# A change to a kernel

A Trainium2 kernel in raw Bass. Each change is traced through the code before it is run; then its result is given, and at the end why.

## The inputs

From the reference program:

~~~python
kernel_name = 'mk_adaln_ffn_d1_seqx_r2_3c370b'
_drawn_inputs = setup_inputs
def setup_inputs(seed: int=0):
    np.random.seed(seed)
    _w = jnp.asarray
    def _rec_inputs():
        import jax
        import jax.numpy as jnp
        _rk = jax.random.key(seed)
        x = -0.0003929 + 0.9999 * jax.random.normal(jax.random.fold_in(_rk, 1), (128, 128, 512), jnp.float32)
        _lenS = 128 - jax.random.randint(jax.random.fold_in(_rk, 7), (128,), 0, max(1, 128 // 4) + 1, jnp.int32)
        _lenS2 = 128 - jax.random.randint(jax.random.fold_in(_rk, 8), (128,), 0, max(1, 128 // 4) + 1, jnp.int32)
        itok_B_0_63 = jax.random.randint(jax.random.fold_in(_rk, 11), (128,), 0, 64, jnp.int32)
        return (x, itok_B_0_63)
    x, itok_B_0_63 = _rec_inputs()
    def _L0_cond_setup():
        import jax, jax.numpy as jnp
        import numpy as np
        NUM_CATEGORIES = 64
        INPUT_DIM = 512
        HIDDEN_DIM = 512
        B = 128
        S = 64
        key = jax.random.key(seed)
        kx, kc, kw = jax.random.split(key, 3)
        x = jax.random.normal(kx, (B, S, INPUT_DIM), dtype=jnp.float32)
        cat_ids = jax.random.randint(kc, (B,), 0, NUM_CATEGORIES, dtype=jnp.int32)
        W = 0.02 * jax.random.normal(kw, (NUM_CATEGORIES, INPUT_DIM, HIDDEN_DIM), dtype=jnp.float32)
        b = jnp.zeros((NUM_CATEGORIES, HIDDEN_DIM), dtype=jnp.float32)
        return {'x': x, 'cat_ids': cat_ids, 'W': W, 'b': b}
    _L0_cond_all = _L0_cond_setup()
    _L0_cond_in = {k: v for k, v in _L0_cond_all.items() if k in ('W', 'b')}
    del _L0_cond_all
    def _L0_ffn_setup():
        import jax, jax.numpy as jnp
        import numpy as np
        EPS = 1e-08
        key = jax.random.key(seed)
        kx, kw = jax.random.split(key)
        x = jax.random.normal(kx, (8, 2048, 512), dtype=jnp.float32)
        weight = jax.random.normal(kw, (512, 512), dtype=jnp.float32) * (1.0 / np.sqrt(512))
        return {'x': x, 'weight': weight}
    _L0_ffn_all = _L0_ffn_setup()
    _L0_ffn_in = {k: v for k, v in _L0_ffn_all.items() if k in ('weight',)}
    del _L0_ffn_all
    return {'x': x, 'itok_B_0_63': itok_B_0_63, 'L0_cond_W': _L0_cond_in['W'], 'L0_cond_b': _L0_cond_in['b'], 'L0_ffn_weight': _L0_ffn_in['weight']}
def setup_inputs(seed=0):
    import zlib
    import numpy as np
    out = dict(_drawn_inputs(seed))
    spreads = {'L0_cond_b': (0.0, 0.1)}
    factors = {}
    for name, (base, spread) in spreads.items():
        noise = np.random.default_rng([zlib.crc32(name.encode()), seed]).standard_normal(out[name].shape)
        drawn = base * np.exp(spread * noise) if base else spread * noise
        out[name] = jnp.asarray(drawn.astype(out[name].dtype))
    for name, factor in factors.items():
        out[name] = (out[name] * factor).astype(out[name].dtype)
    return out
~~~

## The kernel

This version passes the check below. Parts that the changes do not touch are left out, as marked.

~~~python
import concourse.bass as bass
from concourse import mybir
from contextlib import ExitStack
F32 = mybir.dt.float32
F32R = mybir.dt.float32r
BF16 = mybir.dt.bfloat16
I32 = mybir.dt.int32
I16 = mybir.dt.int16
ALU = mybir.AluOpType
ACT = mybir.ActivationFunctionType
AX = mybir.AxisListType
P = 128
EPS = 1e-8
LEVELS = 127.0
HALF_OFFSET = 2.0**14
ROUNDER = 1.5 * 2.0**23 + HALF_OFFSET
NEW, W_OFFSET, BIAS_OFFSET, CATEGORY, XT_ELEMENT, ROWS_ELEMENT, OUT_ELEMENT, COLUMNS = 0, 1, 2, 3, 4, 5, 6, 8
SEED_OFFSET, HI_NEW, HI_OFFSET, HI_COLUMNS = 0, 1, 2, 4
CAT_COLUMNS = 4
def adaln_ffn(nc, x, x_t, itok, cond_w, cond_b, ffn_t, out):
    B, S, D = x.shape
    C, _, W_FREE = cond_w.shape
    H = cond_b.shape[1]
    O = ffn_t.shape[1] // (H // P)
    KD, KH = D // P, H // P
    assert B == P and S == P and O == D and W_FREE == KD * H
    U = 8
    W_RING, BIAS_RING, XT_RING, Q_RING, STAT_RING = 4, 8, 4, 4, 4
    COND_BANKS, PS_RING = 4, 2
    LO_AHEAD, HI_AHEAD, W_AHEAD, XT_AHEAD, ROWS_AHEAD = 3, 4, 6, 5, 1
    X_AHEAD, SEED_AHEAD, T_BEHIND, Y_BEHIND, STORE_BEHIND = 2, 3, 2, 3, 4
    PIECES = 2
    PIECE = W_FREE // PIECES
    BUSY = 12
    ctx = ExitStack()
    with ctx:
        def sb(name, shape, dt=F32):
            return ctx.enter_context(nc.sbuf_tensor("sb_" + name, shape, dt))
        def sem(name):
            return ctx.enter_context(nc.semaphore(name))
        w_raw = sb("w_raw", [P, W_RING * W_FREE])
        w_hi = sb("w_hi", [P, W_RING * W_FREE], F32R)
        w_lo = sb("w_lo", [P, W_RING * W_FREE], F32R)
        bias = sb("bias", [P, BIAS_RING * H])
        x_rows = sb("x_rows", [P, U, D])
        xT_raw = sb("xT_raw", [P, XT_RING, D])
        xT_hi = sb("xT_hi", [P, XT_RING, D], F32R)
        xT_lo = sb("xT_lo", [P, XT_RING, D], F32R)
        a_rounded = sb("a_rounded", [P, Q_RING, H])
        aT = sb("aT", [P, Q_RING, H], BF16)
# ... lines 51 to 54 left out
        ident = sb("ident", [P, P])
        ident_bf = sb("ident_bf", [P, P], BF16)
        ones = sb("ones", [P, P])
        zeros = sb("zeros", [P, H], BF16)
        rounder = sb("rounder", [P, 1])
        free_index = sb("free_index", [P, P])
        part_index = sb("part_index", [P, 1])
        cat_row_i = sb("cat_row_i", [P, B], I32)
        cat_col_i = sb("cat_col_i", [P, 1], I32)
        cat_row = sb("cat_row", [P, B])
        cat_col = sb("cat_col", [P, 1])
# ... lines 66 to 73 stand in the diff
        later_cat = sb("later_cat", [P, B], BF16)
        place = sb("place", [P, B], BF16)
        cat_col_bf = sb("cat_col_bf", [P, 1], BF16)
        part_index_bf = sb("part_index_bf", [P, 1], BF16)
        n_cats_below = sb("n_cats_below", [P, 1], I32)
        slots = sb("slots", [P, 2], I32)
        w_offset_col = sb("w_offset_col", [P, 1], BF16)
        bias_offset_col = sb("bias_offset_col", [P, 1], BF16)
        table = sb("table", [1, B + W_AHEAD + STORE_BEHIND, COLUMNS], I32)
        act_table = sb("act_table", [1, B + HI_AHEAD, HI_COLUMNS], I32)
        ffn_raw = sb("ffn_raw", [P, KH * O])
        ffn_abs = sb("ffn_abs", [P, KH * O], BF16)
        ffn_sum = sb("ffn_sum", [P, 1])
# ... lines 87 to 92 left out
        marks = sb("marks", [P, 1])
        def ps(name, dt=F32, n=512):
            return ctx.enter_context(nc.psum_tensor("ps_" + name, [P, n], dt))
        cond_ps = [ps(f"cond{n}") for n in range(COND_BANKS)]
        y_ps = [ps(f"y{n}") for n in range(PS_RING)]
        aT_ps = [ps(f"aT{n}", BF16, 1024) for n in range(PS_RING)]
        cat_row_loaded = sem("cat_row_loaded")
        cat_col_loaded = sem("cat_col_loaded")
        ffn_loaded = sem("ffn_loaded")
        w0_loaded = [sem(f"w0_loaded{k}") for k in range(KD)]
        bias0_loaded = sem("bias0_loaded")
        xT_loaded = [sem(f"xT_loaded{n}") for n in range(XT_RING)]
        rows_loaded = [sem(f"rows_loaded{n}") for n in range(U)]
        w_loaded = [sem(f"w_loaded{n}") for n in range(U)]
# ... lines 107 to 113 stand in the diff
        ffn_sum_mm_done = sem("ffn_sum_mm_done")
        ffn_scaled = sem("ffn_scaled")
# ... lines 116 to 121 stand in the diff
        elements_mm_done = sem("elements_mm_done")
        table_mm_done = sem("table_mm_done")
        banks_opened = sem("banks_opened")
        w0_hi_done = sem("w0_hi_done")
        w0_lo_done = sem("w0_lo_done")
        x_taken = sem("x_taken")
        absmax_taken = sem("absmax_taken")
        x_hi_done = sem("x_hi_done")
        x_lo_done = sem("x_lo_done")
        w_hi_done = sem("w_hi_done")
        w_lo_done = sem("w_lo_done")
        bias_seeded = sem("bias_seeded")
# ... lines 134 to 144 left out
        def row_of(eng, step, first, n):
            _, values = nc.values_load_multi_w_load_instructions(
                table[0:1, bass.ds(step, 1), first:first + n].rearrange("a s c -> a (s c)"),
                engines=[eng.engine], skip_runtime_bounds_check_because=
                "the table's entries are clamped or ranks among 128 when it is computed")
            return values
        def bounded(eng, value, most):
            return nc.s_assert_within(value, 0, most, skip_runtime_bounds_check_because=
                                      "the table's entries are clamped categories, ranks and slots")
        def w_slot(eng, step):
            new, offset = row_of(eng, step, NEW, 2)
            return bounded(eng, new, 1), bounded(eng, offset, (W_RING - 1) * W_FREE)
        def over_steps(eng, body):
            for u in range(U):
                body(0, u, True, False)
            with eng.Fori(1, B // U - 1) as group:
# ... lines 161 to 163 left out
            for u in range(U):
                body(B - U, u, False, True)
        def xT_landed(step, n):
            return (step - n) * (16 // XT_RING) + 16
        def rows_landed(step, n):
            return (step - n) * (16 // U) + 16
        def w_landed(step, n):
# ... lines 171 to 179 stand in the diff
                             x_rows[:, n, :]).then_inc(stored[n], 16)
            def load_xT(element, n):
                sp.dma_start(xT_raw[:, n, :],
                             x_t[bass.ds(element, 1), :, :].rearrange("a p f -> (a p) f")).then_inc(xT_loaded[n], 16)
            def load_rows(element, n):
                sp.dma_start(x_rows[:, n, :],
                             x[bass.ds(element, 1), :, :].rearrange("a s d -> (a s) d")).then_inc(rows_loaded[n], 16)
            def load_w(new, w_offset, bias_offset, category, n, freed):
                new = bounded(sp, new, 1)
                w_offset = bounded(sp, w_offset, (W_RING - 1) * W_FREE)
                bias_offset = bounded(sp, bias_offset, (BIAS_RING - 1) * H)
                category = bounded(sp, category, C - 1)
                with sp.If(new > 0):
                    if freed is not None:
                        sp.wait_ge(w_lo_done, freed)
                    sp.dma_start(w_raw[:, bass.ds(w_offset, W_FREE)],
                                 cond_w[bass.ds(category, 1), :, :].rearrange("c p f -> (c p) f"),
                                 ).then_inc(w_loaded[n], 16)
                    sp.dma_start(bias[:, bass.ds(bias_offset, H)],
                                 cond_b[bass.ds(category, 1), :].to_broadcast([P, H])).then_inc(w_loaded[n], 16)
# ... lines 200 to 234 stand in the diff
                row = row_of(sp, r + W_AHEAD, NEW, OUT_ELEMENT + 1)
                if not first or u >= STORE_BEHIND:
                    store(bounded(sp, row[OUT_ELEMENT], B - 1), r - STORE_BEHIND, (u - STORE_BEHIND) % U)
                if not last or u + XT_AHEAD < U:
                    sp.wait_ge(x_lo_done, r + XT_AHEAD - XT_RING + 1)
                    load_xT(bounded(sp, row[XT_ELEMENT], B - 1), (u + XT_AHEAD) % XT_RING)
                if not last or u + ROWS_AHEAD < U:
                    n = (u + ROWS_AHEAD) % U
                    if not first or u + ROWS_AHEAD >= U:
                        sp.wait_ge(stored[n], rows_landed(r + ROWS_AHEAD - U, n))
                    load_rows(bounded(sp, row[ROWS_ELEMENT], B - 1), n)
                if not last or u + W_AHEAD < U:
                    load_w(*row[0:4], (u + W_AHEAD) % U, (r + W_AHEAD - W_RING) * PIECES)
            over_steps(sp, body)
            for u in range(U - STORE_BEHIND, U):
                (element,) = row_of(sp, B - U + u + STORE_BEHIND + W_AHEAD, OUT_ELEMENT, 1)
                store(bounded(sp, element, B - 1), B - U + u, u)
            for n in range(U):
# ... lines 253 to 271 stand in the diff
                pool.sem_inc(x_taken, 1)
                pool.tensor_copy(xT_hi[:, m, :], xT_raw[:, m, :]).then_inc(x_hi_done, 1)
# ... lines 274 to 280 stand in the diff
                if not last or u + X_AHEAD < U:
                    if not first or u + X_AHEAD >= XT_RING:
                        pool.wait_ge(cond_mm_done, r + X_AHEAD - XT_RING + 1)
                    split_x(r + X_AHEAD, (u + X_AHEAD) % U)
                s = u % STAT_RING
                if first and u == 0:
                    pool.wait_ge(ffn_scaled, 1)
                pool.wait_ge(absmax_done, r + 1)
                pool.sem_inc(absmax_taken, 1)
                pool.tensor_scalar(y_scale[:, s:s + 1], absmax[:, s:s + 1], EPS, w_step[:, 0:1],
                                   ALU.add, ALU.mult).then_inc(y_scale_done, 1)
            over_steps(pool, body)
        @block.scalar
        def _(act):
            def act_row(step):
                _, (bias_offset, new, offset) = nc.values_load_multi_w_load_instructions(
                    act_table[0:1, bass.ds(step, 1), 0:HI_OFFSET + 1].rearrange("a s c -> a (s c)"),
                    engines=[act.engine], skip_runtime_bounds_check_because=
                    "the table's entries are flags, and places in rings, when it is computed")
                return (bounded(act, bias_offset, (BIAS_RING - 1) * H), bounded(act, new, 1),
                        bounded(act, offset, (W_RING - 1) * W_FREE))
            def seed(bias_offset, n):
                act.activation(cond_ps[n % COND_BANKS][:, :], bias[:, bass.ds(bias_offset, H)],
                               ACT.Copy).then_inc(bias_seeded, 1)
            def split_high(new, offset, step, n):
                with act.If(new > 0):
                    act.wait_ge(w_loaded[n], w_landed(step, n))
                    for piece in range(PIECES):
                        at = offset + piece * PIECE
                        act.activation(w_hi[:, bass.ds(at, PIECE)], w_raw[:, bass.ds(at, PIECE)],
                                       ACT.Copy).then_inc(w_hi_done, 1)
                with act.Else():
# ... lines 313 to 349 stand in the diff
                    act.wait_ge(y_mm_done, step - Q_RING + 1)
                act.activation(aT[:, n % Q_RING, :], aT_ps[n % PS_RING][:, 0:H].bitcast(I16), ACT.Copy,
                               bias=-HALF_OFFSET).then_inc(aT_moved, 1)
            def body(r0, u, first, last):
                r = r0 + u
                if not last or u + SEED_AHEAD < U:
# ... lines 356 to 363 stand in the diff
                if not first or u >= T_BEHIND:
                    move(r - T_BEHIND, (u - T_BEHIND) % U, first)
                if not first or u >= Q_RING:
                    act.wait_ge(aT_done, r - Q_RING + 1)
                act.wait_ge(a_inv_done, r + 1)
                act.activation(a_rounded[:, u % Q_RING, :], cond_ps[u % COND_BANKS][:, :], ACT.Identity,
                               bias=rounder[:, 0:1], scale=a_inv[:, u % STAT_RING:u % STAT_RING + 1]).then_inc(a_rounded_done, 1)
                if last and u == U - 1:
                    for n in range(U - T_BEHIND, U):
                        move(B - U + n, n, False)
                if not last or u + HI_AHEAD < U:
                    split_high(new, offset, r + HI_AHEAD, (u + HI_AHEAD) % U)
            over_steps(act, body)
        @block.vector
        def _(dve):
            begun = [0]
            def begin(instruction):
                begun[0] += 1
# ... lines 382 to 433 stand in the diff
                        at = offset + piece * PIECE
                        dve.wait_ge(w_hi_done, (step - 1) * PIECES + piece + 1)
                        dve.tensor_tensor(w_lo[:, bass.ds(at, PIECE)], w_raw[:, bass.ds(at, PIECE)],
                                          w_hi[:, bass.ds(at, PIECE)].bitcast(F32), ALU.subtract).then_inc(w_lo_done, 1)
                with dve.Else():
                    if type(step) is not int or step > 1:
                        dve.wait_ge(w_lo_done, (step - 1) * PIECES)
                    dve.sem_inc(w_lo_done, PIECES)
            dve.wait_ge(table_done, 1)
            for step in range(1, LO_AHEAD):
                new, offset = w_slot(dve, step)
                split_low(new, offset, step)
            def ternary_begin():
                dve.wait_ge(ffn_sum_mm_done, 1)
                begin(dve.tensor_scalar(w_scale[:, :], y_ps[0][:, 8:9], 1.0 / (O * H), EPS, ALU.mult, ALU.add))
                done()
                begin(dve.tensor_scalar(half_up[:, :], w_scale[:, :], 0.5, None, ALU.mult))
                begin(dve.tensor_scalar(half_down[:, :], w_scale[:, :], -0.5, None, ALU.mult))
                dve.tensor_scalar(w_step[:, :], w_scale[:, :], 1.0 / LEVELS, None, ALU.mult).then_inc(ffn_scaled, 1)
                done()
                dve.tensor_scalar(ffn_minus[:, :], ffn_raw[:, :], half_down[:, 0:1], None,
                                  ALU.is_lt).then_inc(ffn_minus_done, 1)
            def ternary_end():
                dve.wait_ge(ffn_minus_done, 1)
                dve.scalar_tensor_tensor(ffnT[:, :, :].rearrange("p k o -> p (k o)"), ffn_raw[:, :], half_up[:, 0:1],
                                         ffn_minus[:, :], ALU.is_gt, ALU.subtract).then_inc(ffn_ternary, 1)
            def result(step, n):
                s = n % STAT_RING
                dve.wait_ge(y_mm_done, step + 1)
                dve.wait_ge(y_scale_done, step + 1)
                dve.wait_ge(rows_loaded[n], rows_landed(step, n))
                dve.scalar_tensor_tensor(x_rows[:, n, :], y_ps[n % PS_RING][:, :], y_scale[:, s:s + 1],
                                         x_rows[:, n, :], ALU.mult, ALU.add).then_inc(y_done, 1)
            def body(r0, u, first, last):
                r = r0 + u
                s = u % STAT_RING
# ... lines 470 to 475 stand in the diff
                dve.tensor_scalar(a_step[:, s:s + 1], absmax[:, s:s + 1], EPS, 1.0 / LEVELS,
                                  ALU.add, ALU.mult).then_inc(a_step_done, 1)
                dve.wait_ge(a_step_done, r + 1)
                dve.reciprocal(a_inv[:, s:s + 1], a_step[:, s:s + 1]).then_inc(a_inv_done, 1)
                if first and u == 0:
                    ternary_begin()
                elif first and u == 1:
                    ternary_end()
                elif not first or u >= Y_BEHIND:
                    result(r - Y_BEHIND, (u - Y_BEHIND) % U)
                if not last or u + LO_AHEAD < U:
                    split_low(new, offset, r + LO_AHEAD)
            over_steps(dve, body)
            for u in range(U - Y_BEHIND, U):
                result(B - U + u, u)
        @block.tensor
        def _(pe):
# ... lines 493 to 522 stand in the diff
                    pe.wait_ge(ffn_ternary, 1)
                if not first or n >= PS_RING:
                    pe.wait_ge(y_done, step - PS_RING + 1)
                for k in range(KH):
                    last_mm = pe.matmul(y_ps[n % PS_RING][:, :], aT[:, n % Q_RING, k * P:(k + 1) * P],
                                        ffnT[:, k, :], start=(k == 0), stop=(k == KH - 1))
# ... lines 529 to 534 stand in the diff
                for k in range(KH):
                    last_t = pe.transpose(aT_ps[n % PS_RING][:, k * P:(k + 1) * P],
                                          low[:, k * P:(k + 1) * P, 0], ident_bf[:, :])
# ... lines 538 to 551 stand in the diff
                    x_lo_k = xT_lo[:, n, k * P:(k + 1) * P]
# ... lines 553 to 562 stand in the diff
                    second_product(r - Y_BEHIND, (u - Y_BEHIND) % U, first)
                if last and u == U - 1:
                    a_transpose(r - 1, u - 1, False)
                    second_product(r - 2, u - 2, False)
                    second_product(r - 1, u - 1, False)
                    a_transpose(r, u, False)
                    second_product(r, u, False)
            over_steps(pe, body)
def kernel(x, itok_B_0_63, L0_cond_W, L0_cond_b, L0_ffn_weight):
# ... lines 572 to 576 left out
    B, S, D = x.shape
    C, _, H = w.shape
    O = ffn.shape[0]
    x_t = x.reshape(B, S, D // P, P).transpose(0, 3, 2, 1).reshape(B, P, D // P * S)
    w_rows = w.reshape(C, D // P, P, H).transpose(0, 2, 1, 3).reshape(C, P, D // P * H)
    ffn_rows = ffn.T.reshape(H // P, P, O).transpose(1, 0, 2).reshape(P, H // P * O)
    arrays, args = {}, []
    given = {"x": x, "x_t": x_t, "itok": itok_B_0_63, "cond_w": w_rows, "cond_b": L0_cond_b, "ffn_t": ffn_rows}
# ... lines 585 to 591 left out
~~~

## The check

Each version is built for the chip and then run in the instruction-level simulator with its race detector on. The run must end, and the outputs must be finite and agree with the reference within bounds. A version can fail by a data race, a semaphore race, a deadlock, NaN or inf, wrong values, a read of memory that it has not written, or a refusal by the build. The simulator fills memory that was never written with NaN and refuses most reads of bytes that still belong to an earlier tile.

## Change 1, to the kernel above

~~~diff
--- before.py
+++ after.py
@@ -66,8 +66,15 @@
         key_row = sb("key_row", [P, B])
         key_col = sb("key_col", [P, 1])
         key_below = sb("key_below", [P, B])
+        key_base = sb("key_base", [P, B])
+        key_ahead = sb("key_ahead", [P, B])
+        key_own = sb("key_own", [P, B])
         cat_below = sb("cat_below", [P, B])
-        first_ids = sb("first_ids", [1, 3], I32)
+        cat_start = sb("cat_start", [P, 1])
+        first_cat_i = sb("first_cat_i", [1, 1], I32)
+        first_cat = sb("first_cat", [1, 1], I32)
+        next_key = sb("next_key", [1, 1], I32)
+        next_element = sb("next_element", [1, 1], I32)
         n_below = sb("n_below", [P, 1])
         rank = sb("rank", [P, 1])
         is_first = sb("is_first", [P, 1], BF16)
@@ -107,7 +114,12 @@
         stored = [sem(f"stored{n}") for n in range(U)]
         consts_done = sem("consts_done")
         start_dve = sem("start_dve")
+        first_cat_loaded = sem("first_cat_loaded")
         first_there = sem("first_there")
+        next_there = sem("next_there")
+        firsts_there = sem("firsts_there")
+        bias0_added = sem("bias0_added")
+        w0_lo_pool_done = sem("w0_lo_pool_done")
         placed = sem("placed")
         offsets_there = sem("offsets_there")
         ffn_summed = sem("ffn_summed")
@@ -116,6 +128,7 @@
         ffn_minus_done = sem("ffn_minus_done")
         ffn_ternary = sem("ffn_ternary")
         table_done = sem("table_done")
+        ident_there = sem("ident_there")
         act_table_done = sem("act_table_done")
         elements_done = sem("elements_done")
         counts_mm_done = sem("counts_mm_done")
@@ -171,9 +184,10 @@
             return (step - n) * (32 // U) + (0 if n == 0 else 32)
         @block.sync
         def _(sp):
+            sp.dma_start(first_cat_i[:, :], itok[0:1].rearrange("(a b) -> a b", a=1)).then_inc(first_cat_loaded, 16)
             sp.dma_start(cat_row_i[:, :], itok.rearrange("(a b) -> a b", a=1).to_broadcast([P, B])).then_inc(cat_row_loaded, 16)
+            sp.dma_start(xT_raw[:, 0, :], x_t[0, :, :]).then_inc(xT_loaded[0], 16)
             sp.dma_start(cat_col_i[:, :], itok.rearrange("(p a) -> p a", a=1)).then_inc(cat_col_loaded, 16)
-            sp.dma_start(ffn_raw[:, :], ffn_t[:, :]).then_inc(ffn_loaded, 16)
             def store(element, step, n):
                 sp.wait_ge(y_done, step + 1)
                 sp.dma_start(out[bass.ds(element, 1), :, :].rearrange("a s o -> (a s) o"),
@@ -200,35 +214,37 @@
                 with sp.Else():
                     sp.sem_inc(w_loaded[n], 32)
             sp.wait_ge(first_there, 1)
-            _, (category, _, element) = nc.values_load_multi_w_load_instructions(
-                first_ids[0:1, 0:3], engines=[sp.engine], skip_runtime_bounds_check_because=
-                "a clamped category, and an element among 128")
-            element = bounded(sp, element, B - 1)
+            _, (category,) = nc.values_load_multi_w_load_instructions(
+                first_cat[0:1, 0:1], engines=[sp.engine], skip_runtime_bounds_check_because="a clamped category")
             category = bounded(sp, category, C - 1)
-            load_xT(element, 0)
             for k in range(KD):
                 sp.dma_start(w_raw[:, k * H:(k + 1) * H],
                              cond_w[bass.ds(category, 1), :, k * H:(k + 1) * H].rearrange("c p f -> (c p) f"),
                              ).then_inc(w0_loaded[k], 16)
-                if k == 0:
-                    sp.dma_start(bias[:, 0:H], cond_b[bass.ds(category, 1), :].to_broadcast([P, H])
-                                 ).then_inc(bias0_loaded, 16)
-            load_rows(element, 0)
-            sp.wait_ge(elements_done, 3)
-            sp.wait_ge(table_done, 1)
+            sp.wait_ge(next_there, 1)
+            _, (element,) = nc.values_load_multi_w_load_instructions(
+                next_element[0:1, 0:1], engines=[sp.engine], skip_runtime_bounds_check_because="an element among 128")
+            load_xT(bounded(sp, element, B - 1), 1)
+            sp.dma_start(bias[:, 0:H], cond_b[bass.ds(category, 1), :].to_broadcast([P, H])).then_inc(bias0_loaded, 16)
+            sp.dma_start(ffn_raw[:, :], ffn_t[:, :]).then_inc(ffn_loaded, 16)
+            sp.dma_start(x_rows[:, 0, :], x[0, :, :]).then_inc(rows_loaded[0], 16)
             def xT_of(row):
                 (element,) = row_of(sp, row, XT_ELEMENT, 1)
                 return bounded(sp, element, B - 1)
-            for step in range(1, XT_AHEAD):
+            sp.wait_ge(elements_done, 3)
+            for step in range(2, XT_RING):
+                load_xT(xT_of(step + W_AHEAD - XT_AHEAD), step)
+            sp.wait_ge(table_done, 1)
+            for step in range(1, W_RING):
+                load_w(*row_of(sp, step, NEW, 4), step, None)
+            for step in range(XT_RING, XT_AHEAD):
                 element = xT_of(step + W_AHEAD - XT_AHEAD)
-                if step >= XT_RING:
-                    sp.wait_ge(x_lo_done, step - XT_RING + 1)
+                sp.wait_ge(x_lo_done, step - XT_RING + 1)
                 load_xT(element, step % XT_RING)
-                if step < W_RING:
-                    load_w(*row_of(sp, step, NEW, 4), step, None)
             for step in range(W_RING, W_AHEAD):
                 if step == W_RING:
-                    sp.wait_ge(w0_lo_done, KD)
+                    sp.wait_ge(w0_lo_done, KD // 2)
+                    sp.wait_ge(w0_lo_pool_done, KD // 2)
                 load_w(*row_of(sp, step, NEW, 4), step, None if step == W_RING else PIECES * (step - W_RING))
             def body(r0, u, first, last):
                 r = r0 + u
@@ -253,19 +269,19 @@
                 sp.wait_ge(stored[n], 16 * (B // U))
         @block.gpsimd
         def _(pool):
-            pool.memset(ident[:, :], 1.0).then_inc(consts_done, 1)
-            pool.memset(ones[:, :], 1.0).then_inc(consts_done, 1)
-            pool.memset(rounder[:, :], ROUNDER).then_inc(consts_done, 1)
+            pool.memset(zeros[:, :], 0.0).then_inc(consts_done, 1)
             pool.iota(free_index[:, :], [[1, P]], base=0, channel_multiplier=0,
                       allow_small_or_imprecise_dtypes=True).then_inc(consts_done, 1)
             pool.iota(part_index[:, :], [[1, 1]], base=0, channel_multiplier=1,
                       allow_small_or_imprecise_dtypes=True).then_inc(consts_done, 1)
-            pool.memset(zeros[:, :], 0.0).then_inc(consts_done, 1)
+            pool.memset(ident[:, :], 1.0).then_inc(consts_done, 1)
+            pool.wait_ge(consts_done, 4)
+            pool.affine_select(out=ident[:, :], in_=ident[:, :], compare_op=ALU.is_equal, fill=0.0,
+                               base=0, pattern=[[-1, P]], channel_multiplier=1).then_inc(consts_done, 1)
+            pool.memset(rounder[:, :], ROUNDER).then_inc(consts_done, 1)
             pool.memset(table[:, :, :], 0).then_inc(consts_done, 1)
             pool.memset(act_table[:, :, :], 0).then_inc(consts_done, 1)
-            pool.wait_ge(consts_done, 8)
-            pool.affine_select(out=ident[:, :], in_=ident[:, :], compare_op=ALU.is_equal, fill=0.0,
-                               base=0, pattern=[[-1, P]], channel_multiplier=1).then_inc(consts_done, 1)
+            pool.memset(ones[:, :], 1.0).then_inc(consts_done, 1)
             def split_x(step, n):
                 m = n % XT_RING
                 pool.wait_ge(xT_loaded[m], xT_landed(step, m))
@@ -274,7 +290,12 @@
                 pool.wait_ge(x_hi_done, step + 1)
                 pool.tensor_tensor(xT_lo[:, m, :], xT_raw[:, m, :], xT_hi[:, m, :].bitcast(F32),
                                    ALU.subtract).then_inc(x_lo_done, 1)
-            for step in range(X_AHEAD):
+            split_x(0, 0)
+            for k in range(0, KD, 2):
+                pool.wait_ge(w0_hi_done, k + 1)
+                pool.tensor_tensor(w_lo[:, k * H:(k + 1) * H], w_raw[:, k * H:(k + 1) * H],
+                                   w_hi[:, k * H:(k + 1) * H].bitcast(F32), ALU.subtract).then_inc(w0_lo_pool_done, 1)
+            for step in range(1, X_AHEAD):
                 split_x(step, step)
             def body(r0, u, first, last):
                 r = r0 + u
@@ -313,37 +334,42 @@
                     if type(step) is not int or step > 1:
                         act.wait_ge(w_hi_done, (step - 1) * PIECES)
                     act.sem_inc(w_hi_done, PIECES)
-            act.wait_ge(consts_done, 3)
-            act.activation(marks[:, 0:1], rounder[:, :], ACT.Abs)
+            act.wait_ge(consts_done, 1)
+            act.activation(marks[:, 0:1], zeros[:, 0:1], ACT.Abs)
+            def w0_high(k):
+                act.wait_ge(w0_loaded[k], 16)
+                act.activation(w_hi[:, k * H:(k + 1) * H], w_raw[:, k * H:(k + 1) * H],
+                               ACT.Copy).then_inc(w0_hi_done, 1)
+            w0_high(0)
+            w0_high(1)
+            act.wait_ge(consts_done, 8)
             act.wait_ge(elements_mm_done, 1)
             for column, behind in ((XT_ELEMENT, W_AHEAD - XT_AHEAD), (ROWS_ELEMENT, W_AHEAD - ROWS_AHEAD),
                                    (OUT_ELEMENT, W_AHEAD + STORE_BEHIND)):
                 act.activation(table[:, behind:behind + B, column], y_ps[1][0:1, 0:B],
                                ACT.Copy).then_inc(elements_done, 1)
+            for k in range(2, KD):
+                w0_high(k)
+            act.wait_ge(table_done, 1)
+            for step in range(1, SEED_AHEAD):
+                (bias_offset,) = row_of(act, step, BIAS_OFFSET, 1)
+                bias_offset = bounded(act, bias_offset, (BIAS_RING - 1) * H)
+                act.wait_ge(w_loaded[step], 32)
+                if step == 1:
+                    act.wait_ge(banks_opened, COND_BANKS - 2)
+                    act.wait_ge(bias0_loaded, 16)
+                seed(bias_offset, step)
+            act.activation(act_table[:, HI_AHEAD - SEED_AHEAD:HI_AHEAD - SEED_AHEAD + B, SEED_OFFSET], table[:, 0:B, BIAS_OFFSET],
+                           ACT.Copy).then_inc(act_table_done, 1)
+            act.activation(act_table[:, 0:B, HI_NEW:HI_OFFSET + 1], table[:, 0:B, NEW:W_OFFSET + 1],
+                           ACT.Copy).then_inc(act_table_done, 1)
+            act.wait_ge(act_table_done, 2)
+            for step in range(1, HI_AHEAD):
+                _, new, offset = act_row(step)
+                split_high(new, offset, step, step)
             act.wait_ge(ffn_loaded, 16)
             act.activation(ffn_abs[:, :], ffn_raw[:, :], ACT.Abs,
                            accum_out=ffn_sum[:, 0:1]).then_inc(ffn_summed, 1)
-            for k in range(KD):
-                act.wait_ge(w0_loaded[k], 16)
-                act.activation(w_hi[:, k * H:(k + 1) * H], w_raw[:, k * H:(k + 1) * H],
-                               ACT.Copy).then_inc(w0_hi_done, 1)
-                if k == 0:
-                    act.wait_ge(banks_opened, COND_BANKS - 1)
-                    act.wait_ge(bias0_loaded, 16)
-                    seed(0, 0)
-            act.wait_ge(table_done, 1)
-            table_ps = cond_ps[COND_BANKS - 1][0:1, :].rearrange("a (b c) -> a b c", c=CAT_COLUMNS)
-            act.activation(act_table[:, HI_AHEAD - SEED_AHEAD:HI_AHEAD - SEED_AHEAD + B, SEED_OFFSET], table_ps[:, :, BIAS_OFFSET],
-                           ACT.Copy).then_inc(act_table_done, 1)
-            act.activation(act_table[:, 0:B, HI_NEW:HI_OFFSET + 1], table_ps[:, :, NEW:W_OFFSET + 1],
-                           ACT.Copy).then_inc(act_table_done, 1)
-            act.wait_ge(act_table_done, 2)
-            for step in range(1, HI_AHEAD):
-                bias_offset, new, offset = act_row(step)
-                split_high(new, offset, step, step)
-                if step > HI_AHEAD - SEED_AHEAD:
-                    act.wait_ge(w_loaded[step - 1], 32)
-                    seed(bias_offset, step - 1)
             def move(step, n, first):
                 act.wait_ge(aT_done, step + 1)
                 if not first or n >= Q_RING:
@@ -356,8 +382,8 @@
                     bias_offset, new, offset = act_row(r + HI_AHEAD)
                     n = (u + SEED_AHEAD) % U
                     act.wait_ge(w_loaded[n], w_landed(r + SEED_AHEAD, n))
-                    if first and (u + SEED_AHEAD) == COND_BANKS - 1:
-                        act.wait_ge(banks_opened, COND_BANKS)
+                    if first and u + SEED_AHEAD == COND_BANKS - 1:
+                        act.wait_ge(banks_opened, COND_BANKS - 1)
                     if not first or u + SEED_AHEAD >= COND_BANKS:
                         act.wait_ge(a_rounded_done, r + SEED_AHEAD - COND_BANKS + 1)
                     seed(bias_offset, n)
@@ -382,52 +408,58 @@
                 instruction.then_inc(start_dve, 1)
             def done():
                 dve.wait_ge(start_dve, begun[0])
+            dve.wait_ge(first_cat_loaded, 16)
+            dve.tensor_scalar(first_cat[:, :], first_cat_i[:, :], 0.0, float(C - 1), ALU.max, ALU.min).then_inc(first_there, 1)
             dve.wait_ge(cat_row_loaded, 16)
             begin(dve.tensor_scalar(cat_row[:, :], cat_row_i[:, :], 0.0, float(C - 1), ALU.max, ALU.min))
-            dve.wait_ge(consts_done, 9)
-            done()
-            begin(dve.scalar_tensor_tensor(key_row[:, :], cat_row[:, :], float(B), free_index[:, :], ALU.mult, ALU.add))
-            begin(dve.tensor_reduce(first_ids[0:1, 0:1], cat_row[0:1, :], AX.X, ALU.min))
-            done()
-            begin(dve.tensor_reduce(first_ids[0:1, 1:2], key_row[0:1, :], AX.X, ALU.min))
-            done()
-            dve.tensor_scalar(first_ids[0:1, 2:3], first_ids[0:1, 1:2], B - 1, None, ALU.bitwise_and).then_inc(first_there, 1)
+            dve.wait_ge(consts_done, 5)
+            done()
+            begin(dve.scalar_tensor_tensor(key_base[:, :], cat_row[:, :], float(B), free_index[:, :], ALU.mult, ALU.add))
+            begin(dve.tensor_scalar(key_ahead[:, :], cat_row[:, :], cat_row[:, 0:1], -float(2 * C * B), ALU.is_equal, ALU.mult))
+            done()
+            begin(dve.tensor_tensor(key_row[:, :], key_base[:, :], key_ahead[:, :], ALU.add))
+            done()
+            begin(dve.tensor_reduce(next_key[:, :], key_row[0:1, 1:B], AX.X, ALU.min))
+            begin(dve.scalar_tensor_tensor(key_own[:, :], key_row[:, :], 1.0, ident[:, :], ALU.mult, ALU.mult,
+                                           accum_out=key_col[:, 0:1]))
+            done()
+            dve.tensor_scalar(next_element[:, :], next_key[:, :], B - 1, None, ALU.bitwise_and).then_inc(next_there, 1)
+            begin(dve.tensor_copy(part_index_bf[:, :], part_index[:, :]))
+            begin(dve.tensor_tensor(cat_start[:, :], key_col[:, :], part_index[:, :], ALU.subtract))
+            begin(dve.tensor_scalar(key_below[:, :], key_row[:, :], key_col[:, 0:1], 0.0, ALU.is_lt, ALU.add,
+                                    accum_out=rank[:, 0:1]))
+            done()
+            dve.tensor_scalar(place[:, :], free_index[:, :], rank[:, 0:1], None, ALU.is_equal).then_inc(placed, 1)
+            begin(dve.tensor_scalar(cat_below[:, :], key_row[:, :], cat_start[:, 0:1], 0.0, ALU.is_lt, ALU.add,
+                                    accum_out=n_below[:, 0:1]))
+            begin(dve.tensor_scalar(later_cat[:, :], key_row[:, :], -float(B), cat_start[:, 0:1], ALU.add, ALU.is_ge))
             dve.wait_ge(cat_col_loaded, 16)
-            begin(dve.tensor_scalar(cat_col[:, :], cat_col_i[:, :], 0.0, float(C - 1), ALU.max, ALU.min))
-            done()
-            begin(dve.scalar_tensor_tensor(key_col[:, :], cat_col[:, :], float(B), part_index[:, :], ALU.mult, ALU.add))
-            begin(dve.tensor_scalar(cat_below[:, :], cat_row[:, :], cat_col[:, 0:1], None, ALU.is_lt))
-            begin(dve.tensor_scalar(later_cat[:, :], cat_row[:, :], cat_col[:, 0:1], None, ALU.is_gt))
-            done()
-            begin(dve.tensor_copy(cat_col_bf[:, :], cat_col[:, :]))
-            begin(dve.tensor_copy(part_index_bf[:, :], part_index[:, :]))
-            begin(dve.tensor_scalar(key_below[:, :], key_row[:, :], key_col[:, 0:1], None, ALU.is_lt))
-            begin(dve.tensor_reduce(n_below[:, :], cat_below[:, :], AX.X, ALU.add))
-            done()
-            begin(dve.tensor_reduce(rank[:, :], key_below[:, :], AX.X, ALU.add))
-            done()
-            begin(dve.tensor_tensor(is_first[:, :], rank[:, :], n_below[:, :], ALU.is_equal))
-            begin(dve.tensor_scalar(place[:, :], free_index[:, :], rank[:, 0:1], None, ALU.is_equal))
-            done()
-            dve.sem_inc(placed, 1)
-            dve.wait_ge(counts_mm_done, 1)
-            begin(dve.tensor_copy(n_cats_below[:, :], y_ps[0][:, 0:1]))
-            done()
-            begin(dve.tensor_scalar(slots[:, 0:1], n_cats_below[:, :], W_RING - 1, None, ALU.bitwise_and))
-            begin(dve.tensor_scalar(slots[:, 1:2], n_cats_below[:, :], BIAS_RING - 1, None, ALU.bitwise_and))
-            done()
-            begin(dve.tensor_scalar(w_offset_col[:, :], slots[:, 0:1], float(W_FREE), None, ALU.mult))
-            begin(dve.tensor_scalar(bias_offset_col[:, :], slots[:, 1:2], float(H), None, ALU.mult))
-            begin(dve.tensor_copy(ident_bf[:, :], ident[:, :]))
-            done()
-            dve.sem_inc(offsets_there, 1)
-            dve.wait_ge(table_mm_done, 1)
-            dve.tensor_copy(table[:, 0:B, 0:CAT_COLUMNS],
-                            cond_ps[COND_BANKS - 1][0:1, :].rearrange("a (b c) -> a b c", c=CAT_COLUMNS)).then_inc(table_done, 1)
-            for k in range(KD):
+            begin(dve.tensor_scalar(cat_col_bf[:, :], cat_col_i[:, :], 0.0, float(C - 1), ALU.max, ALU.min))
+            done()
+            dve.tensor_tensor(is_first[:, :], rank[:, :], n_below[:, :], ALU.is_equal).then_inc(firsts_there, 1)
+            def w0_low(k):
                 dve.wait_ge(w0_hi_done, k + 1)
                 dve.tensor_tensor(w_lo[:, k * H:(k + 1) * H], w_raw[:, k * H:(k + 1) * H],
                                   w_hi[:, k * H:(k + 1) * H].bitcast(F32), ALU.subtract).then_inc(w0_lo_done, 1)
+            w0_low(1)
+            dve.wait_ge(counts_mm_done, 1)
+            begin(dve.tensor_copy(n_cats_below[:, :], y_ps[0][:, 0:1]))
+            done()
+            begin(dve.tensor_scalar(slots[:, 0:1], n_cats_below[:, :], W_RING - 1, None, ALU.bitwise_and))
+            begin(dve.tensor_scalar(slots[:, 1:2], n_cats_below[:, :], BIAS_RING - 1, None, ALU.bitwise_and))
+            done()
+            begin(dve.tensor_scalar(w_offset_col[:, :], slots[:, 0:1], float(W_FREE), None, ALU.mult))
+            begin(dve.tensor_scalar(bias_offset_col[:, :], slots[:, 1:2], float(H), None, ALU.mult))
+            done()
+            dve.sem_inc(offsets_there, 1)
+            dve.wait_ge(table_mm_done, 1)
+            dve.wait_ge(consts_done, 7)
+            dve.tensor_copy(table[:, 0:B, 0:CAT_COLUMNS],
+                            cond_ps[COND_BANKS - 1][0:1, :].rearrange("a (b c) -> a b c", c=CAT_COLUMNS)).then_inc(table_done, 1)
+            w0_low(3)
+            begin(dve.tensor_copy(ident_bf[:, :], ident[:, :]))
+            done()
+            dve.sem_inc(ident_there, 1)
             def split_low(new, offset, step):
                 with dve.If(new > 0):
                     for piece in range(PIECES):
@@ -470,6 +502,10 @@
                 if not last or u + LO_AHEAD < U:
                     new, offset = w_slot(dve, r + LO_AHEAD)
                 dve.wait_ge(cond_mm_done, r + 1)
+                if first and u == 0:
+                    dve.wait_ge(bias0_loaded, 16)
+                    dve.tensor_tensor(cond_ps[0][:, :], cond_ps[0][:, :], bias[:, 0:H], ALU.add).then_inc(bias0_added, 1)
+                    dve.wait_ge(bias0_added, 1)
                 dve.tensor_reduce(absmax[:, s:s + 1], cond_ps[u % COND_BANKS][:, :], AX.X, ALU.max,
                                   apply_absolute_value=True).then_inc(absmax_done, 1)
                 dve.wait_ge(absmax_done, r + 1)
@@ -493,30 +529,23 @@
             def open_bank(n):
                 pe.matmul(cond_ps[n][:, :], zeros[:, 0:P], zeros[:, :], start=True, stop=True,
                           skip_group_check=True).then_inc(banks_opened, 1)
-            pe.wait_ge(consts_done, 6)
-            for n in range(COND_BANKS - 1):
+            pe.wait_ge(consts_done, 1)
+            for n in range(1, COND_BANKS - 1):
                 open_bank(n)
+            for _ in range(BUSY):
+                pe.matmul(cond_ps[0][:, :], zeros[:, 0:P], zeros[:, :], start=True, stop=True)
             pe.wait_ge(placed, 1)
-            pe.matmul(y_ps[0][:, 0:1], later_cat[:, :], is_first[:, :], start=True, stop=True).then_inc(counts_mm_done, 1)
             pe.matmul(y_ps[1][0:1, 0:B], part_index_bf[:, 0:1], place[:, :], start=True, stop=True).then_inc(elements_mm_done, 1)
             table_ps = cond_ps[COND_BANKS - 1][0:1, :].rearrange("a (b c) -> a b c", c=CAT_COLUMNS)
+            pe.wait_ge(firsts_there, 1)
+            pe.matmul(y_ps[0][:, 0:1], later_cat[:, :], is_first[:, :], start=True, stop=True).then_inc(counts_mm_done, 1)
             pe.matmul(table_ps[:, :, NEW], is_first[:, 0:1], place[:, :], start=True, stop=False, skip_group_check=True)
             pe.matmul(table_ps[:, :, CATEGORY], cat_col_bf[:, 0:1], place[:, :], start=False, stop=False, skip_group_check=True)
-            pe.wait_ge(offsets_there, 1)
-            pe.matmul(table_ps[:, :, W_OFFSET], w_offset_col[:, 0:1], place[:, :], start=False, stop=False, skip_group_check=True)
-            pe.matmul(table_ps[:, :, BIAS_OFFSET], bias_offset_col[:, 0:1], place[:, :], start=False, stop=True,
-                      skip_group_check=True).then_inc(table_mm_done, 1)
-            def keep_busy(n):
-                for _ in range(n):
-                    pe.matmul(y_ps[1][:, :], zeros[:, 0:P], zeros[:, :], start=True, stop=True)
-            pe.wait_ge(elements_done, 3)
-            keep_busy(BUSY // 2)
-            pe.wait_ge(table_done, 1)
-            pe.wait_ge(act_table_done, 2)
-            open_bank(COND_BANKS - 1)
-            pe.wait_ge(ffn_summed, 1)
-            pe.matmul(y_ps[0][:, 8:9], ones[:, :], ffn_sum[:, :], start=True, stop=True).then_inc(ffn_sum_mm_done, 1)
-            keep_busy(BUSY - BUSY // 2)
+            def rest_of_table():
+                pe.wait_ge(offsets_there, 1)
+                pe.matmul(table_ps[:, :, W_OFFSET], w_offset_col[:, 0:1], place[:, :], start=False, stop=False, skip_group_check=True)
+                pe.matmul(table_ps[:, :, BIAS_OFFSET], bias_offset_col[:, 0:1], place[:, :], start=False, stop=True,
+                          skip_group_check=True).then_inc(table_mm_done, 1)
             def second_product(step, n, first):
                 pe.wait_ge(aT_moved, step + 1)
                 if first and n == 0:
@@ -529,6 +558,8 @@
                 last_mm.then_inc(y_mm_done, 1)
             def a_transpose(step, n, first):
                 pe.wait_ge(a_rounded_done, step + 1)
+                if first and n == 0:
+                    pe.wait_ge(ident_there, 1)
                 if not first or n >= PS_RING:
                     pe.wait_ge(aT_moved, step - PS_RING + 1)
                 low = a_rounded[:, n % Q_RING, :].bitcast(BF16).rearrange("p (h two) -> p h two", two=2)
@@ -538,14 +569,18 @@
                 last_t.then_inc(aT_done, 1)
             def body(r0, u, first, last):
                 r = r0 + u
-                _, offset = w_slot(pe, r)
                 start = first and u == 0
+                if start:
+                    offset = 0
+                else:
+                    _, offset = w_slot(pe, r)
                 pe.wait_ge(x_lo_done, r + 1)
-                pe.wait_ge(bias_seeded, r + 1)
+                if not start:
+                    pe.wait_ge(bias_seeded, r)
                 n = u % XT_RING
                 for k in range(KD):
                     if start:
-                        pe.wait_ge(w0_lo_done, k + 1)
+                        pe.wait_ge((w0_lo_pool_done, w0_lo_done)[k % 2], k // 2 + 1)
                     elif k * PIECES % KD == 0:
                         pe.wait_ge(w_lo_done, (r - 1) * PIECES + k * PIECES // KD + 1)
                     x_hi_k = xT_hi[:, n, k * P:(k + 1) * P]
@@ -553,10 +588,19 @@
                     w_hi_k = w_hi[:, bass.ds(offset + k * H, H)]
                     w_lo_k = w_lo[:, bass.ds(offset + k * H, H)]
                     ps_cond = cond_ps[u % COND_BANKS][:, :]
-                    pe.matmul(ps_cond, x_hi_k, w_hi_k, start=False, stop=False, skip_group_check=True)
+                    pe.matmul(ps_cond, x_hi_k, w_hi_k, start=(start and k == 0), stop=False, skip_group_check=True)
                     pe.matmul(ps_cond, x_hi_k, w_lo_k, start=False, stop=False, skip_group_check=True)
                     last_mm = pe.matmul(ps_cond, x_lo_k, w_hi_k, start=False, stop=(k == KD - 1), skip_group_check=True)
+                    if start and k == 1:
+                        rest_of_table()
                 last_mm.then_inc(cond_mm_done, 1)
+                if start:
+                    pe.wait_ge(table_done, 1)
+                    open_bank(COND_BANKS - 1)
+                if first and u == 1:
+                    pe.wait_ge(ffn_summed, 1)
+                    pe.wait_ge(consts_done, 9)
+                    pe.matmul(y_ps[0][:, 8:9], ones[:, :], ffn_sum[:, :], start=True, stop=True).then_inc(ffn_sum_mm_done, 1)
                 if not first or u >= T_BEHIND:
                     a_transpose(r - T_BEHIND, (u - T_BEHIND) % U, first)
                 if not first or u >= Y_BEHIND:
~~~

### Trace

1. Inventory of the diff.
   - Buffers: adds `key_base`, `key_ahead`, `key_own`, `cat_start`, `first_cat_i`, `first_cat`, `next_key`, `next_element`; drops `first_ids`. Adds seven semaphores.
   - sync: loads `itok[0]`, `x_t[0]` and `x[0]` statically, step 1's xT from `next_element`, and splits the preload loops.
   - gpsimd: reorders the constants; takes w0 low parts k=0,2.
   - scalar: w0 high parts early, drops seed 0, seeds steps 1 and 2, builds `act_table` from `table`.
   - vector: new keys and accumulators, w0 low parts k=1,3, bias added into `cond_ps[0]`.
   - tensor: BUSY products into bank 0, the W_OFFSET and BIAS_OFFSET table products after k=1, bank 3 opened after step 0, and the ffn sum after step 1.

2. `consts_done`: zeros 1, free_index 2, part_index 3, ident memset 4, affine_select 5 behind `pool.wait_ge(consts_done, 4)`, rounder 6, table 7, act_table 8, ones 9. Each Q7 core takes its instructions in order, so full completions come in this order too. PE and ACT wait for 1 and read zeros. DVE waits for 5 and reads free_index, part_index and ident. The DVE table copy waits for 7; ACT waits for 8 before `table`, `act_table` and rounder; PE waits for 9 before ones. Every first read is covered.

3. Keys, with C=64 and B=128. `key_ahead` is -16384 where the category equals element 0's, else 0. Element 0 then has the least key, since its index is 0 in the leading category. That agrees with the static loads of `x_t[0]`, `x[0]` and category `first_cat`. `next_key` is the minimum over columns 1 to 127, the rank 1 element. As -16384 is a multiple of 128, `bitwise_and` with 127 on the negative int32 still gives the index. All values are exact in fp32.

4. `key_own` multiplies by ident and accumulates into `key_col`. Would the accumulator fold by addition? A sum gives the diagonal, `key_row[p,p]`; a product would give zero. The Trainium skill does not say which fold this instruction form uses. Addition is the natural reading, and a small doubt stays. The `tensor_scalar` forms carry `0.0, ALU.is_lt, ALU.add`, so their count is a sum either way.

5. `cat_start = key_col - part_index` is the category's base. `cat_below` counts keys under it. `later_cat` tests key-128 >= base. For the leading category the base+128 is at most -8192, and other keys are at least 0, so all others count as later. For another category, leading keys are negative and are not later. The product of `later_cat` and `is_first` gives distinct earlier categories, 0 for the leader, matching w slot 0 and bias slot 0.

6. DVE read-after-write. `cat_row` is followed by `done()`, then `key_base` and `key_ahead`, `done()`, `key_row`, `done()`, `next_key` and `key_own`, `done()`. `cat_start` and `rank` are followed by `done()` before `place`, `cat_below` and `later_cat`. `cat_col_bf` and the two last are followed by `done()` before `is_first`. `placed` therefore covers `part_index_bf`, and `firsts_there` covers `later_cat` and `cat_col_bf`. Nothing is read early.

7. Start-up cycle? `first_cat` releases sync, which issues all four w0 loads before waiting for `next_there`. ACT does highs 0 and 1. Pool does `split_x(0, 0)`, then low 0; DVE does low 1 before waiting for `counts_mm_done`, which PE issued before step 0. PE runs k=0 and k=1, then `rest_of_table()` waits for `offsets_there`. DVE reaches that without needing k=2. ACT has passed `elements_mm_done`, so highs 2 and 3 follow. Pool low 2 needs `w0_hi_done` 3; DVE low 3 needs 4, after the table copy. PE finishes step 0. No cycle here.

8. Second part: DVE body 0 enters `ternary_begin`, waiting for `ffn_sum_mm_done`, which PE sends after step 1's products. Does step 1 need DVE body 0? It needs `x_lo_done` 2 (Pool prelude), `bias_seeded` 1 (ACT prelude) and `w_lo_done` 2 (`split_low` 1, DVE prelude). ACT sends `ffn_summed` before its body. Pool body 0 waits for `ffn_scaled` only after splitting step 2. It resolves.
   Sync step 4 waits for `w0_lo_done` 2 and `w0_lo_pool_done` 2; step 5 waits for `w_lo_done` 2; body 0 loads step 6 at `w_lo_done` 4, from splits 1 and 2 in the prelude. These come without body 0.

9. Bank 0: the BUSY products leave zeros, then k=0 has `start=True` over all 512 columns. The later products accumulate. DVE waits for `cond_mm_done` 1 and `bias0_loaded` 16, adds in place with one PSUM input and fp32 output, then waits for `bias0_added`. Step 4's seed waits for `a_rounded_done` 1, behind that add. The bits stay set by step 0's products, as engine writes do not change them (the Trainium skill's PSUM page), so step 4 adds onto its seed.

10. Banks 1 and 2 are opened first, count 2; ACT waits for `COND_BANKS - 2` = 2 before seeding step 1. Bank 3 holds the table: NEW has start, and the other columns find cleared bits and overwrite. DVE's copy sends `table_done`, PE waits, opens bank 3, count 3. ACT in body 0 waits for 3 before seeding step 3. ACT no longer reads that bank, so no reader is left unordered.

11. `bias_seeded` loses one increment: seeds 1, 2, then r+3. PE at step r needs r: step 1 needs 1, step 3 needs 3, step 127 needs 127. The count agrees. A repeated first category uses bias slot 0; ACT waits for `bias0_loaded` before seed 1.

12. PE's removed `elements_done` wait: ACT reads `y_ps[1]`, and PE rewrites it at step 1's second product, in trip u=4. Sync waits for `elements_done` 3 before loading xT of step 2, Pool then sends `x_lo_done` 3, and PE waits for it at u=2. That chain orders the read. `y_ps[0]` column 0 is read before `offsets_there`; column 8 is read before `ffn_ternary`.

13. Ring reuse. w slot 0 is read by DVE and Pool low parts, both awaited before step 4's DMA. `w_hi` slot 0 is rewritten by ACT after `a_inv_done` 1, hence after PE's step 0. Bias slot 0 can be replaced at step 8, at `w_lo_done` 8, which requires DVE's body 1, after the bias add. xT slot 0 waits for `x_lo_done` 1.

14. Tables. `act_table` column 0 is shifted by 1, so row r+4 gives bias of step r+3; NEW and W_OFFSET go to columns 1 and 2 unshifted. ACT waits for `table_done`, then `act_table_done` 2. Sync's xT row for step 2 is row 3, with a shift of 1 giving table row step+1: step 2. The code confirms it: `xT_of(step + W_AHEAD - XT_AHEAD)` is row 3, matching `behind` = 1. `ident_bf` is covered by `ident_there` before the first transpose. Growth in SBUF is about 1.5 KiB.

15. No ordering, count or value fault was found. The riskiest new access is the DVE in-place add to bank 0, closed by `cond_mm_done` before it and by `bias0_added` and the step 4 seed's wait after it. The residual doubt is the accumulator form of step 4. The forecast is a pass.

Verdict before the run: it passes the check (chance of passing: 85 in 100).

### Result

The version passed the check. It also gave the right result on a Trainium2 chip.

## Why change 1 passed

A near version failed with a data race:

~~~text
RaceCondition: Single-core race (core 0)
WRITE(sb_table) without proper synchronization with prior op WRITE(sb_table) which is Pool instruction #12, but this WRITE is only synchronized with Pool instructions through #10.
Prior Instruction I-1611 :  PL Memset out=[dt.int32@sb_table_set:[[1104, 1], [1, 1104]]] mode=Const constant=0  update:S[consts_done]++1
Current Instruction I-1883 : ACT Activation wait:S[elements_mm_done]>=1 out=[dt.int32@sb_table_set+12:[[1104, 1], [8, 128]]] in=[dt.float32@ps_y1_set:[[512, 1], [1, 128]], 0, 1, 0] func=ActivationFunctionType.Copy  update:S[elements_done]++1
  F
~~~

From that version to this one:

~~~diff
--- before.py
+++ after.py
@@ -343,4 +343,5 @@
             w0_high(0)
             w0_high(1)
+            act.wait_ge(consts_done, 8)
             act.wait_ge(elements_mm_done, 1)
             for column, behind in ((XT_ELEMENT, W_AHEAD - XT_AHEAD), (ROWS_ELEMENT, W_AHEAD - ROWS_AHEAD),
~~~

The most exposed place is the element columns. ACT writes `table[:, behind:behind + B, column]`, while Pool now runs `pool.memset(table[:, :, :], 0)` after the affine_select and the rounder memset, as increment 7 of `consts_done`.

In the near version ACT waits only for `elements_mm_done`. That chain runs through PE's `placed` to DVE's `dve.wait_ge(consts_done, 5)`, so it covers Pool only up to the affine_select. The rounder and table memsets are the next two Pool instructions. This fits the message: the ACT write is synchronized through Pool #10, while the table memset is #12. The zeroing could land over element numbers already written.

`act.wait_ge(consts_done, 8)` puts increments 6, 7 and 8 (rounder, table, act_table) before ACT's first table write. DVE's own table copy has `dve.wait_ge(consts_done, 7)`. The rule, that two engines' writes to the same bytes need a semaphore chain between them, comes from the message and from the skill's account of unsynchronized engines.

The in-place bias add holds as well: `cond_mm_done` precedes it, `bias0_added` follows it, and step 4's seed waits for `a_rounded_done` 1.

The trace in hindsight. Step 2 decided it: "ACT waits for 8 before `table`, `act_table` and rounder" is the closing line for the near version's race, though step 15 named the bank 0 add as the riskiest access.

Step 1 is false: "Adds seven semaphores". The diff adds six: `first_cat_loaded`, `next_there`, `firsts_there`, `bias0_added`, `w0_lo_pool_done`, `ident_there`.

Step 4 rested on a guess, that the accumulator of `scalar_tensor_tensor` adds. The right result in the simulator and on the chip settles that doubt, since a product would have given a zero `key_col` and wrong ranks.

To carry over. When constant initialisations are reordered behind a counted semaphore, recount for each engine which increment its first write or read of each buffer is ordered after, including buffers that are zeroed first and then partly overwritten by another engine.
